# A change to a kernel

A Trainium2 kernel in raw Bass. Each change is traced through the code before it is run; then its result is given, and at the end why.

## The kernel

This version passes the check below. Parts that the changes do not touch are left out, as marked.

~~~python
import concourse.bass as bass
import numpy as np
from concourse import mybir
from contextlib import ExitStack
F32 = mybir.dt.float32
BF16 = mybir.dt.bfloat16
F32R = mybir.dt.float32r
ALU = mybir.AluOpType
ACT = mybir.ActivationFunctionType
AX = mybir.AxisListType.X
P = 128
NB, SEQ = 4, 256
QT = SEQ // P
TT_ = NB * QT
TOK = NB * SEQ
H = 16
DH0, DH1 = 64, 8
INNER = H * DH0
FF = 512
# ... lines 20 to 23 left out
def columns(sizes):
    at, n = {}, 0
    for name, size in sizes:
        at[name] = (n, n + size)
        n += size
    return at, n
W0, W0N = columns([("mod", 768), ("qkv", 3 * INNER), ("out", INNER), ("w1", FF), ("w2", FF)])
# ... lines 31 to 35 left out
COL, COLN = columns([("c", NB), ("b_mod", 6), ("b1", 4), ("t1b1", 1), ("t1b2", 2), ("t2b1", 1), ("t2b2", 2),
                     ("wn1", 1), ("wn2", 1), ("embb", 2), ("ng", 1), ("nb", 1), ("sng", 1), ("snb", 1), ("bk3", 1)])
ROW, ROWN = columns([("gates", 2 * P), ("b_out", P), ("b2", P), ("bqkv1", 3 * P), ("bo1", P), ("ni", P),
# ... lines 39 to 45 left out
TABLES = [("cos", QT * 2 * DH1), ("sin", QT * 2 * DH1), ("ident", P), ("blocks", P),
          ("sel", NB * P), ("inv_n", 11)]
def cond_seq_kernel(nc, x, w0, w1, w2, wa2, w3, col, row, adr, tab, out):
    ctx = ExitStack()
    with ctx:
        sems = {}
        def S(name):
            if name not in sems:
                sems[name] = ctx.enter_context(nc.semaphore(name))
            return sems[name]
        def sb(name, shape, dt=F32):
            return ctx.enter_context(nc.sbuf_tensor(name, shape, dt))
        w0s, w1s, w3s = sb("w0s", [P, W0N]), sb("w1s", [P, W1N]), sb("w3s", [P, W3N])
        w2s = sb("w2s", [P, W2N])
        wa2s = sb("wa2s", [AC, 6 * P])
        cols, rows = sb("cols", [P, COLN]), sb("rows", [P, ROWN])
        adrs = sb("adrs", [NB, ADRN])
        TAB, TABN = columns(TABLES)
        tabs = sb("tabs", [P, TABN])
        ident = tabs[:, slice(*TAB["ident"])]
# ... lines 66 to 68 left out
        def part(t, at, name, a=0, b=None):
            s, e = at[name]
            return t[:, s + a:(e if b is None else s + b)]
        xs = sb("xs", [P, TT_, P])
        xn = sb("xn", [P, TT_, P])
        tab_ = sb("tab_", [P, 2 * TT_, P])
        ta, tb = tab_[:, 0:TT_, :], tab_[:, TT_:2 * TT_, :]
        xT = sb("xT", [P, TOK])
        big = sb("big", [P, 4 * TOK])
        bns = sb("bns", [P, TT_, 6])
        mv = sb("mv", [P, TT_, 2])
        rstd = sb("rstd", [P, TT_])
        gates = sb("gates", [P, NB, 2, P])
# ... lines 82 to 86 left out
        silu_rep = big[:, 0:NB * P].rearrange("p (b d) -> p b d", b=NB)
        def views(area, *named):
            found, n = [], 0
            for shape in named:
                size = int(np.prod(shape))
                v = area[:, n:n + size]
                if len(shape) > 1:
                    names = "abc"[:len(shape)]
                    v = v.rearrange(f"p ({' '.join(names)}) -> p {' '.join(names)}",
                                    **{k: d for k, d in zip(names, shape)})
# ... lines 97 to 102 stand in the diff
        wsum = sb("wsum", [P, len(QUANT)])
        wclip = sb("wclip", [P, len(QUANT)])
        wscale = sb("wscale", [P, len(QUANT)])
        a4s = sb("a4s", [NB, 8])
        a4T = sb("a4T", [P, 6, NB], BF16)
        qmx = xn[:, 0, :]
        km = sb("km", [P, NB])
        ks = sb("ks", [P, NB])
        def placed(name, shape, dt=F32):
            return ctx_area.enter_context(nc.sbuf_tensor(name, shape, dt))
        with ExitStack() as ctx_area:
            qaT = placed("qaT", [P, 4, TOK], F32R)
            kaT = placed("kaT", [P, 4, TOK], F32R)
            kaM = placed("kaM", [P, H, SEQ], F32R)
            vpad = placed("vpad", [P, TOK + 96])
        vtm = vpad[:, 0:TOK].rearrange("p (t d) -> p t d", d=P)
        LAYER1_END = 8 * TOK + H * SEQ + TOK + 96
        AREA = H * SEQ + 8 * SEQ + QT * INNER + 3 * QT * SEQ + 2 * QT * SEQ + QT * INNER + 8 * SEQ
# ... lines 121 to 128 stand in the diff
        u3 = u3.rearrange("p h (j t d) -> p h j t d", j=3, t=4)
        hidn, = views(area[:, U_AT:], (TT_, FF))
        JUNK_AT = U_AT + TT_ * FF
        junk, qi, qiT, hq, hqT = views(areab[:, 2 * JUNK_AT:], (2, FF), (3, TT_, P), (3, TOK), (QT, FF), (2, 4, P))
        CTX_AT = JUNK_AT + (2 * FF + 2 * 3 * TOK + QT * FF + 2 * 4 * P) // 2
        ctx3, = views(area[:, CTX_AT:], (NB, P))
# ... lines 135 to 141 stand in the diff
        qka = big[:, :].rearrange("p (s i t d) -> p s i t d", s=2, i=2, t=QT)
        junk1, = views(tb[:, 4:8, :].rearrange("p t d -> p (t d)").bitcast(BF16), (2, FF))
        aT1 = [big[:, 3584:4096], xT[:, 512:1024]]
        a4 = big[0:NB, 0:3 * 2 * ADA].rearrange("p (a n) -> p a n", a=3)
        params = adrs[:, 0:OUT6]
        w2q = w0s[:, :].bitcast(BF16)[:, 0:W2N]
        wa2q = w0s[0:AC, :].bitcast(BF16)[:, W2N:W2N + 6 * P]
        bank = [ctx.enter_context(nc.psum_tensor(f"bank{i}", [P, 512], F32)) for i in range(8)]
        bankb = [b[:, :].bitcast(BF16) for b in bank]
        block = ctx.enter_context(nc.Block())
        def row_bc(r, n):
            return r.unsqueeze(1).to_broadcast([r.shape[0], n, r.shape[1]])
# ... lines 154 to 180 left out
            return [(lo, min(lo + 384, width)) for lo in range(0, width, 384)]
        WEAVE = {"wa0": 2, "wa1": 12, "wa2": 25, "wa3": 35, "wr": 47, "wa4": 49}
        OUT_STEP = 61
        USE, TOP, WORTH, SCALE, CLIP, TURN, TAKE, PRODUCT, RESULT = 1, 2, 3, 4, 5, 6, 7, 8, 9
        NH = NB * H
# ... lines 186 to 192 stand in the diff
            t = qka[:, b % 2, i].rearrange("p t (h r d) -> p (t h) r d", r=4, d=DH1)
            t = t[:, :, low::2, :] if i == 0 else t[:, :, 2 * low:2 * low + 2, :]
            return t.bitcast(dt) if dt is not F32 else t
        def masked_key(n):
            r, g, at = 32 * (n % 4), n % H // 4, n // H * SEQ
            return kaM[r:r + 32, n % H, :], kaT[r:r + 32, g, at:at + SEQ]
# ... lines 199 to 211 left out
        def _(sp):
            sp.dma_start(cols[:, :], col).then_inc(S("col_in"), 16)
            sp.dma_start(xs[:, :, :], x.rearrange("(t p) d -> p t d", p=P)).then_inc(S("x_in"), 16)
            sp.dma_start(part(w0s, W0, "mod"), w0[:, 0:768]).then_inc(S("wmod_in"), 16)
            sp.dma_start(tabs[:, :], tab).then_inc(S("tab_in"), 16)
            for i in range(3):
                lo, hi = 768 + i * INNER, 768 + (i + 1) * INNER
                sp.dma_start(w0s[:, lo:hi], w0[:, lo:hi]).then_inc(S(("wq0_in", "wk0_in", "wv0_in")[i]), 16)
            sp.dma_start(rows[:, :], row[0, :].partition_broadcast(P)).then_inc(S("row_in"), 16)
            sp.dma_start(w0s[:, 768 + 3 * INNER:W0N], w0[:, 768 + 3 * INNER:W0N]).then_inc(S("w0_in"), 16)
# ... lines 222 to 226 left out
            for half in range(2):
                sp.wait_ge(S("result"), half + 1)
                sp.dma_start(out[half * 512:(half + 1) * 512, :].rearrange("(t p) d -> p t d", p=P),
                             ta[:, half * 4:half * 4 + 4, :]).then_inc(S("out_stored"), 16)
            sp.wait_ge(S("out_stored"), 32)
        @block.gpsimd
# ... lines 233 to 245 stand in the diff
                n, (eps, width) = dev_index(tag), DEVIATIONS[tag]
                for half in which:
                    r = dev2[:, n, 4 * half:4 * half + 4]
                    if tag in STATS:
                        pool.wait_ge(S("stats"), nth(STATS, tag, half))
                        pool.tensor_scalar(r, mv[:, 4 * half:4 * half + 4, 1], eps, None, ALU.add
# ... lines 252 to 261 left out
            def whole_weights(name, lo=0, hi=None):
                j = QI[name]
                r = AC if name == "wa2" else P
                src = wa2s[:, :] if name == "wa2" else part(w2s, W2, name)
                dst = wa2q[:, :] if name == "wa2" else part(w2q, W2, name)
                src, dst = src[:, lo:hi], dst[:, lo:hi]
                pool.tensor_scalar(src, src, wscale[0:r, j:j + 1], MAGIC, ALU.mult, ALU.add).then_inc(S("wq_step"), 1)
                pool.wait_ge(S("wq_step"), steps[0] + 1)
                pool.tensor_scalar(src, src, MAGIC, 1.0, ALU.subtract, ALU.min).then_inc(S("wq_step"), 1)
# ... lines 271 to 296 left out
            for tag in list(DEVIATIONS)[2:]:
                if tag != "hh":
                    deviation(tag)
                else:
                    for t in range(TT_):
                        pool.wait_ge(S("m2_h"), t + 1)
                        pool.tensor_tensor(hidn[:, t, :], big[:, t * FF:(t + 1) * FF], part(rows, ROW, "nm2"),
                                           ALU.mult).then_inc(S("m2_hn"), 1)
# ... lines 305 to 307 left out
        def _(act):
            def acti(o, i, f, **kw):
                return nc.scalar.activation(o, i, f, **kw)
            act.wait_ge(S("col_in"), 16)
            acti(silu_c[:, :], part(cols, COL, "c"), ACT.Silu).then_inc(S("silu_c"), 1)
            def modulated(tag, half, scale, bias, f=ACT.Identity):
                act.wait_ge(S("normed_T"), nth(NORMS, tag, half))
                for b in (2 * half, 2 * half + 1):
                    acti(xT[:, b * SEQ:(b + 1) * SEQ], bank[6 + half][:, (b % 2) * SEQ:(b % 2 + 1) * SEQ],
                         f, scale=scale(b), bias=bias(b)).then_inc(S("xT"), 1)
            def squares(tag, half, src, into):
# ... lines 319 to 321 left out
                for t in half_of(half):
                    m = acti(into[:, half, (t % 4) * P:(t % 4 + 1) * P], src(t), ACT.Square,
                             accum_out=sq[:, n, t:t + 1])
                m.then_inc(S("squared"), 1)
            def core_exp(A, n, slot, half, gslot, hg, g=None):
                act.wait_ge(S(A.tag + "_max"), n + 1)
                act.wait_ge(S(A.tag + "_T"), n + 1)
                if g is not None:
                    act.wait_ge(S(A.tag + "_norm"), g + 1)
                for q in range(QT):
                    e = acti(A.prob[:, slot, q, :], bank[half][:, q * SEQ:(q + 1) * SEQ], ACT.Exp,
                             bias=nmax[:, half, q:q + 1], accum_out=rsum[:, gslot, q, hg:hg + 1])
                e.then_inc(S(A.tag + "_exp"), 1)
# ... lines 335 to 369 stand in the diff
                    r = AC if name == "wa2" else P
                    src = wa2s[:, :] if name == "wa2" else part(w2s, W2, name)
                    done = wsums[0]
                    if done:
                        act.wait_ge(S("wsum"), done)
                    acti(into[0:r, 0:src.shape[1]], src, ACT.Abs, accum_out=wsum[0:r, j:j + 1]).then_inc(S("wsum"), 1)
                    wsums[0] += 1
            wsums = [0]
            act.wait_ge(S("w2_in"), 32)
            act.wait_ge(S("wsum_zero"), 1)
            weight_sums(("wa4",), big[:, :].bitcast(BF16))
            act.wait_ge(S("t_mm"), 1)
            for i in range(2):
                acti(hid1[:, i, :], bank[3][:, 4 * i:4 * i + 4], ACT.Silu,
                     bias=part(cols, COL, ("t1b1", "t2b1")[i])).then_inc(S("hid1"), 1)
            weight_sums(("wa1", "wa3"), big[:, :].bitcast(BF16))
            act.wait_ge(S("wsum"), wsums[0])
            for half in range(2):
                modulated("n0b", half, lambda b: mod0[:, 4, b:b + 1], lambda b: mod0[:, 3, b:b + 1])
            for u in range(8):
                act.wait_ge(S("m0_hmm"), u + 1)
                j, half = u % 4, u // 4
                acti(big[:, j * TOK + half * 512:j * TOK + half * 512 + 512], bank[u][:, :], ACT.Gelu,
                     bias=part(cols, COL, "b1", j, j + 1)).then_inc(S("m0_h"), 1)
# ... lines 394 to 404 left out
            def high_parts(b):
                for i, x_ in enumerate((ta, tb)):
                    if b >= 2:
                        act.wait_ge(S("a1_part"), 4 * (b - 2) + 2 * (i + 1))
                    acti(hi_of(b, i), x_[:, b * QT:(b + 1) * QT, :].rearrange("p t (h d) -> p (t h) d", d=DH1)
                         .unsqueeze(2).to_broadcast([P, QT * H, 2, DH1]), ACT.Copy).then_inc(S("a1_hi"), 1)
# ... lines 411 to 420 left out
            acti(SRC["wa0"], SRC["wa0"], ACT.Silu).then_inc(S("silu_row"), 1)
            act.sem_inc(S("a1_exp"), 2)
            def ada_square(name):
                n, width = list(ADA_DEVIATIONS).index(name), ADA_DEVIATIONS[name]
                acti(a4[:, 1, 0:width], SRC[name], ACT.Square, accum_out=a4s[:, 2:3]).then_inc(S("ada_square"), 1)
# ... lines 426 to 431 left out
            def weave(i):
                if i == WEAVE["wa2"] - 1:
                    act.wait_ge(S("ada_piece"), ada_pieces("wa2"))
                    acti(a4[:, 0, 0:ADA], a4[:, 2, 0:ADA], ACT.Silu).then_inc(S("silu_row"), 1)
# ... lines 436 to 451 left out
            def take_outputs(half):
                act.wait_ge(S("a1_aTmm"), half + 1)
                acti(aT1[half], bank[6][:, :], ACT.Copy).then_inc(S("a1_aT"), 1)
# ... lines 455 to 457 left out
            for n in range(NH):
# ... lines 459 to 461 left out
                if n + H < NH:
                    dst, src = masked_key(n + H)
                    acti(dst, src, ACT.Copy).then_inc(S("a1_kM"), 1)
# ... lines 465 to 483 left out
            def turned(k):
                name, half = WHOLE[k]
                act.wait_ge(S("whole_T"), k + 1)
                acti(qiT[:, PLACE[name], half * 512:half * 512 + 512], bankb[6 + k % 2][:, 0:512],
                     ACT.Copy).then_inc(S("whole_Ts"), 1)
# ... lines 489 to 533 left out
            def hidden_squares(t):
# ... lines 535 to 537 left out
                m = acti(junk[:, t % 2, :], big[:, t * FF:(t + 1) * FF], ACT.Square,
                         accum_out=sq[:, dev_index("hh"), t:t + 1])
                m.then_inc(S("m2_square"), 1)
                if t % 4 == 3:
                    act.wait_ge(S("m2_square"), t + 1)
                    act.sem_inc(S("squared"), 1)
            def hidden_turned(t):
                act.wait_ge(S("m2_hqT"), t + 1)
                acti(hqT[:, t % 2, :, :], bankb[t % 2][:, 0:512], ACT.Copy).then_inc(S("m2_hqTs"), 1)
            act.wait_ge(S("squared"), 2 * len(SQUARED) - 2)
            for t in range(2 * TT_):
                if t < TT_:
                    act.wait_ge(S("m2_mm"), t + 1)
                    acti(big[:, t * FF:(t + 1) * FF], bank[2 * (t % 2) + 2][:, :], ACT.Silu,
                         scale=am2[:, t // 4, 0, t % 4:t % 4 + 1]).then_inc(S("m2_silu"), 1)
# ... lines 553 to 563 left out
            for half in range(2):
                act.wait_ge(S("l3_kmm"), half + 1)
                acti(fT[:, half * 512:half * 512 + 512], bank[half][:, :], ACT.Identity,
                     bias=part(cols, COL, "bk3")).then_inc(S("l3_k"), 1)
            for b in range(NB):
                act.wait_ge(S("l3_kmax"), b // 2 + 1)
                acti(fT[:, b * SEQ:(b + 1) * SEQ], fT[:, b * SEQ:(b + 1) * SEQ], ACT.Exp, bias=km[:, b:b + 1],
                     accum_out=ks[:, b:b + 1]).then_inc(S("l3_kexp"), 1)
            def exp_queries(half):
                act.wait_ge(S("l3_qsub"), half + 1)
                h4 = slice(4 * half, 4 * half + 4)
                acti(ta[:, h4, :], ta[:, h4, :], ACT.Exp).then_inc(S("l3_qexp"), 1)
            exp_queries(0)
            for half in range(2):
                act.wait_ge(S("l3_kT"), half + 1)
                acti(tb[:, 4 * half:4 * half + 4, :], two(half), ACT.Copy).then_inc(S("l3_kt"), 1)
            exp_queries(1)
            for half in range(2):
                act.wait_ge(S("l3_qT"), half + 1)
                acti(xT[:, half * 512:half * 512 + 512], bank[3 + half][:, :], ACT.Copy).then_inc(S("l3_q"), 1)
                act.wait_ge(S("l3_y"), half + 1)
                acti(ta[:, 4 * half:4 * half + 4, :], two(half), ACT.Copy).then_inc(S("l3_ys"), 1)
# ... lines 586 to 588 left out
        def _(pe):
            mm = nc.tensor.matmul
# ... lines 591 to 612 left out
            def scores(A, n, half, queries, keys):
                pe.wait_ge(S(A.tag + "_exp"), n + 1)
                for q in range(QT):
                    m = mm(bank[half][:, q * SEQ:(q + 1) * SEQ], queries(q), keys, start=True, stop=True)
                m.then_inc(S(A.tag + "_S"), 1)
            def turn(A, n, slot, half):
                pe.wait_ge(S(A.tag + "_exp"), n + 3)
                pe.wait_ge(S(A.tag + "_pT"), n + 1)
                for k in range(QT):
                    for q in range(QT):
                        m = nc.tensor.transpose(bank[2 + half][:, k * SEQ + q * P:k * SEQ + (q + 1) * P],
                                                A.prob[:, slot, q, k * P:(k + 1) * P], ident)
                m.then_inc(S(A.tag + "_T"), 1)
            def values(A, n, half, gslot, hg, v, g=None):
                pe.wait_ge(S(A.tag + "_pT"), n + 3)
                if g is not None:
                    pe.wait_ge(S(A.tag + "_norm"), g + 1)
                for q in range(QT):
                    o = q * SEQ + hg * A.dh
                    for k in range(QT):
                        m = mm(bank[4 + gslot][:, o:o + v(k).shape[1]], A.pT[:, half, k, q * P:(q + 1) * P], v(k),
# ... lines 634 to 723 stand in the diff
                       start=True, stop=True)
            m.then_inc(S("t_mm"), 1)
            pe.wait_ge(S("hid1"), 2)
            for i in range(2):
                for half in range(2):
                    m = mm(bank[4][:, 8 * i + 4 * half:8 * i + 4 * half + 4],
                           part(w1s, W1, ("t1w2", "t2w2")[i], half * P, (half + 1) * P), hid1[:, i, :],
                           start=True, stop=True)
            pe.wait_ge(S("w3_in"), 16)
            for half in range(2):
# ... lines 734 to 740 stand in the diff
                pe.wait_ge(S(ready[0]), ready[1])
                for t in half_of(half):
                    for j in range(4):
                        m = mm(two(to)[:, t % 4, :], big[:, j * TOK + t * P:j * TOK + (t + 1) * P],
                               part(w, at, name, j * P, (j + 1) * P), start=(j == 0), stop=(j == 3))
                m.then_inc(S(tag), 1)
            for u in range(8):
                j, half = u % 4, u // 4
                pe.wait_ge(S("xT"), NB + (4 if u >= 4 else 2))
# ... lines 750 to 757 left out
            pe.sem_inc(S("a1_T"), 3)
            pe.sem_inc(S("a1_PV"), 2)
            normed_T("n1a", 0)
            for t in range(TT_):
                if t % QT == 0:
                    pe.wait_ge(S("xT"), 2 * NB + t // QT + 1)
# ... lines 764 to 773 left out
            mm(bank[4][:, 0:len(QUANT)], ones[:, :], wsum[:, :], start=True, stop=True).then_inc(S("wsum_mm"), 1)
# ... lines 775 to 811 left out
            def turn_outputs(half):
                pe.wait_ge(S("a1_norm"), 2 + 8 * (half + 1))
                for t in half_of(half):
                    m = nc.tensor.transpose(two(6)[:, t % 4, :], att1[:, t, :], ident)
                m.then_inc(S("a1_aTmm"), 1)
# ... lines 817 to 822 left out
            for i in range(NH + 3):
                if i < NH:
                    g, at = i % H // 4, i // H * SEQ
                    if i < H:
                        pe.wait_ge(S("a1_kM0"), i + 1)
                    else:
                        pe.wait_ge(S("a1_kM"), i - H + 1)
# ... lines 830 to 856 left out
            for u in range(16):
                half, j, up = u // 8, (u % 8) // 2, u % 2
                if u in (0, 8):
                    pe.wait_ge(S("xT"), 3 * NB + 2 * half + 2)
# ... lines 861 to 990 left out
        def _(dve):
            V = nc.vector
            chain = [0]
            def link(ins):
                chain[0] = chain[0] + 1
                ins.then_inc(S("dve_step"), 1)
                dve.wait_ge(S("dve_step"), chain[0])
            def tt(o, a, b, op=ALU.mult):
                return V.tensor_tensor(o, a, b, op)
            def ts(o, a, s1, s2, op0, op1=ALU.bypass):
                return V.tensor_scalar(o, a, s1, s2, op0, op1) if s2 is not None else V.tensor_scalar(o, a, s1, None, op0)
            def by_tile(v):
                return v.unsqueeze(2).to_broadcast([P, v.shape[1], P])
            def mark(ins):
                chain[0] += 1
                ins.then_inc(S("dve_step"), 1)
                return chain[0]
            def after(step):
                dve.wait_ge(S("dve_step"), step)
# ... lines 1010 to 1056 left out
            def worths(tag, half, at, n, weight, step):
# ... lines 1058 to 1065 left out
                V.scalar_tensor_tensor(a, a, 1.0 / 127.0, wclip[:, QI[weight]:QI[weight] + n].unsqueeze(2)
                                       .to_broadcast([P, n, 4]), ALU.mult, ALU.mult).then_inc(S("l2_scale"), 1)
# ... lines 1068 to 1073 left out
            def residual(half, src, at, j, ready, n):
# ... lines 1075 to 1080 left out
                tt(xs[:, h4, :], xs[:, h4, :], ta[:, h4, :], ALU.add).then_inc(S("x_ready"), 1)
            V.memset(wsum[:, :], 0.0).then_inc(S("wsum_zero"), 1)
            dve.wait_ge(S("silu_c"), 1)
            V.tensor_copy(silu_rep[:, :, :], silu_c[:, :].unsqueeze(2).to_broadcast([P, NB, P])).then_inc(S("silu_rep"), 1)
# ... lines 1085 to 1091 left out
            ts(rstd[:, :], mv[:, :, 1], 1e-5, None, ALU.add).then_inc(S("n0a_stats"), 1)
# ... lines 1093 to 1098 left out
            V.tensor_copy(identb[:, :], ident).then_inc(S("identb"), 1)
# ... lines 1100 to 1102 left out
            ts(mod0[:, 1:5:3, :], mod0[:, 1:5:3, :], 1.0, None, ALU.add).then_inc(S("mod0"), 1)
# ... lines 1104 to 1110 left out
            def top(A, n, half):
                dve.wait_ge(S(A.tag + "_S"), n + 1)
                V.tensor_reduce(nmax[:, half, :], bank[half][:, :].rearrange("p (q k) -> p q k", q=QT), AX,
                                ALU.max, negate=True).then_inc(S(A.tag + "_max"), 1)
            def take(A, n, half):
                dve.wait_ge(S(A.tag + "_T"), n + 4)
                dve.wait_ge(S(A.tag + "_PV"), n + 1)
                V.tensor_copy(A.pT[:, half, :, :].rearrange("p k q -> p (k q)"),
                              bank[2 + half][:, :]).then_inc(S(A.tag + "_pT"), 1)
            def normalise(A, g, n, gslot, dst):
                dve.wait_ge(S(A.tag + "_PV"), n + 3)
                V.reciprocal(rrec[:, :, :], rsum[:, gslot, :, :]).then_inc(S(A.tag + "_rrec"), 1)
                dve.wait_ge(S(A.tag + "_rrec"), g + 1)
                w = 4 * A.dh
                for q in range(QT):
                    m = tt(dst(q).rearrange("p (h d) -> p h d", d=A.dh),
# ... lines 1127 to 1175 stand in the diff
            link(tt(ada1[:, 0:2, :], bank[4][:, 0:8].rearrange("p (j b) -> p j b", b=NB),
                    part(cols, COL, "t1b2").unsqueeze(2).to_broadcast([P, 2, NB]), ALU.add))
            link(tt(ada1[:, 2:4, :], bank[4][:, 8:16].rearrange("p (j b) -> p j b", b=NB),
                    part(cols, COL, "t2b2").unsqueeze(2).to_broadcast([P, 2, NB]), ALU.add))
            for i, w in ((0, "wn1"), (2, "wn2")):
                link(ts(ada1[:, i, :], ada1[:, i, :], 1.0, part(cols, COL, w), ALU.add, ALU.mult))
            link(tt(emb3[:, :, :], bank[4][:, 16:24].rearrange("p (j b) -> p j b", b=NB),
                    part(cols, COL, "embb").unsqueeze(2).to_broadcast([P, 2, NB]), ALU.add))
            link(ts(emb3[:, 0, :], emb3[:, 0, :], 1.0, None, ALU.add))
            link(V.scalar_tensor_tensor(emb3[:, 1, :], emb3[:, 0, :], part(cols, COL, "snb"), emb3[:, 1, :],
                                        ALU.mult, ALU.add))
            ts(emb3[:, 0, :], emb3[:, 0, :], part(cols, COL, "sng"), None, ALU.mult).then_inc(S("ada_cols"), 1)
            def mlp_out(half):
# ... lines 1189 to 1194 left out
                tt(xs[:, h4, :], xs[:, h4, :], ta[:, h4, :], ALU.add).then_inc(S("x_ready"), 1)
# ... lines 1196 to 1198 left out
            for s in ("a1_pT", "a1_norm"):
                dve.sem_inc(S(s), 2)
# ... lines 1201 to 1233 left out
            V.reciprocal(wscale[:, :], wclip[:, :]).then_inc(S("wscale"), 1)
            dve.wait_ge(S("a1_taken"), 4 * NB)
            dve.wait_ge(S("kaM_zero"), 2)
            def first_key(n):
                dst, src = masked_key(n)
                V.tensor_copy(dst, src).then_inc(S("a1_kM0"), 1)
# ... lines 1240 to 1247 left out
            def weave(i):
                for n, name in enumerate(ADA_NAMES):
# ... lines 1250 to 1256 left out
                    if s == USE:
# ... lines 1258 to 1260 left out
                        V.scalar_tensor_tensor(row, SRC[name], a4s[:, 2:3], part(adrs, ADR, "na" + name[2]),
                                               ALU.mult, ALU.mult).then_inc(S("ada_row"), 1)
# ... lines 1263 to 1269 left out
                    if s == SCALE:
                        dve.wait_ge(S("ada_worth"), n + 1)
                        ts(row, row, a4s[:, 4:5], MAGIC, ALU.mult, ALU.add).then_inc(S("ada_row"), 1)
                    if s == CLIP:
                        dve.wait_ge(S("ada_row"), 3 * n + 2)
                        ts(row, row, MAGIC + 127.0, MAGIC - 128.0, ALU.min, ALU.max).then_inc(S("ada_row"), 1)
                    if s == TAKE:
                        dve.wait_ge(S("ada_qT"), n + 1)
                        ts(a4T[0:r, 0:chs, :], bank[6][0:r, 0:4 * chs].rearrange("p (c b) -> p c b", b=NB), MAGIC, None,
                           ALU.subtract).then_inc(S("ada_qTs"), 1)
# ... lines 1280 to 1288 left out
                if i == WEAVE["wr"] + USE:
                    dve.wait_ge(S("ada_rstd"), 5)
                    V.scalar_tensor_tensor(SRC["wa4"], SRC["wr"], a4s[:, 2:3], part(adrs, ADR, "wr"), ALU.mult,
                                           ALU.mult).then_inc(S("ada_src"), 1)
# ... lines 1293 to 1446 left out
            for half in range(2):
                dve.wait_ge(S("l3_k"), half + 1)
                V.tensor_reduce(km[:, 2 * half:2 * half + 2],
                                fT[:, half * 512:half * 512 + 512].rearrange("p (b t) -> p b t", b=2), AX, ALU.max,
                                negate=True).then_inc(S("l3_kmax"), 1)
# ... lines 1452 to 1456 left out
            for half in range(2):
                hs = heads_of(half)
                for t in half_of(half):
                    dve.wait_ge(S("l3_qv"), t // 2 * 2 + 2)
                    src = bank[2 + t // 2][:, (t % 2) * 2 * P:(t % 2 + 1) * 2 * P]
# ... lines 1462 to 1491 left out
def shape_tables():
    at, n = columns(TABLES)
# ... lines 1494 to 1500 left out
    scale = np.float32(DH1) ** np.float32(-0.5)
# ... lines 1502 to 1514 left out
def kernel(**inputs):
# ... lines 1516 to 1535 left out
    rows = np.concatenate([bm[2 * P:3 * P], bm[5 * P:], L(0, "b_out"), L(0, "b2"), L(1, "bq"), L(1, "bk"),
# ... lines 1537 to 1549 left out
~~~

## The check

Each version is built for the chip and then run in the instruction-level simulator with its race detector on. The run must end, and the outputs must be finite and agree with the reference within bounds. A version can fail by a data race, a semaphore race, a deadlock, NaN or inf, wrong values, a read of memory that it has not written, or a refusal by the build. The simulator fills memory that was never written with NaN and refuses most reads of bytes that still belong to an earlier tile.

## Change 1, to the kernel above

~~~diff
--- before.py
+++ after.py
@@ -97,6 +97,7 @@
                 found.append(v)
                 n += size
             return found
+        nmax0, rsum0, rrec0 = sb("nmax0", [P, 4, QT]), sb("rsum0", [P, 4, QT]), sb("rrec0", [P, 4, QT])
         nmax = sb("nmax", [P, 2, QT])
         rsum = sb("rsum", [P, 2, QT, 4])
         rrec = sb("rrec", [P, QT, 4])
@@ -121,8 +122,12 @@
         area = sb("area", [P, AREA])
         areab = area[:, :].bitcast(BF16)
         qk, turned = views(area[:, LAYER1_END:], (2, 2 * P), (2 * P,))
-        kTm, qT, vs, prob, pT, att, aT = views(
-            area[:, :], (H, SEQ), (8, SEQ), (QT, INNER), (3, QT, SEQ), (2, QT, SEQ), (QT, INNER), (8, SEQ))
+        qT, kT, vs, pT = views(area[:, :], (2, 8 * SEQ), (2, 8 * SEQ), (2, QT * INNER), (4, QT * SEQ))
+        prob, aT = views(big[:, :], (4, QT * SEQ), (8 * SEQ,))
+        qT, kT = (v.rearrange("p s (c k) -> p s c k", c=8) for v in (qT, kT))
+        vs = vs.rearrange("p s (k d) -> p s k d", k=QT)
+        pT, prob = (v.rearrange("p s (k q) -> p s k q", k=QT) for v in (pT, prob))
+        aT = aT.rearrange("p (c q) -> p c q", c=8)
         par, fT, fTm = views(area[:, :], (NB, OUT6), (TOK,), (TT_, P))
         U_AT = NB * OUT6 + TOK + TT_ * P
         u3, = views(area[:, U_AT:], (2, 3 * 4 * P))
@@ -135,7 +140,7 @@
         NORMS_AT = CTX_AT + NB * P
         dev2, sq, top2, am2, qs = views(area[:, NORMS_AT:], (11, TT_), (11, TT_), (2, 12), (2, 12), (2, 12))
         top2, am2, qs = (v.rearrange("p h (j t) -> p h j t", j=3) for v in (top2, am2, qs))
-        xTb, yb, xf = tb[:, 0:QT, :].rearrange("p a b -> p (a b)"), tb[:, 4:4 + QT, :], tb[:, 6:6 + QT, :]
+        yb = tb[:, 4:4 + QT, :]
         att1 = xn
         pT1 = xT[:, :].rearrange("p (s k q) -> p s k q", s=2, k=QT)
         prob1 = tab_[:, 0:12, :].rearrange("p (s q a) d -> p s q (a d)", s=3, q=QT)
@@ -186,7 +191,26 @@
         class Core:
             def __init__(self, tag, dh, prob, pT):
                 self.tag, self.dh, self.prob, self.pT = tag, dh, prob, pT
-        A0, A1 = Core("a0", DH0, prob, pT), Core("a1", DH1, prob1, pT1)
+        A1 = Core("a1", DH1, prob1, pT1)
+        PAIRS = NB * H // 2
+        UNITS = 12
+        UNIT_STEP = [(0, 1), (2, 3), (), (4, 5), (6, 7), (8, 9), (10,), (11,)]
+        def unit_bank(i):
+            return 4 + i % 4 if i < 8 else 7
+        def unit_taken(i):
+            b, j = i // UNITS, i % UNITS
+            if j < 4:
+                return "a0_qv", 8 * b + j + 1
+            if j < 8:
+                return "a0_k", 4 * b + j - 3
+            return "a0_qv", 8 * b + j - 3
+        def step_units(s):
+            b, j = s // 8 + 1, s % 8
+            if s < 2:
+                first = [8 + 2 * s, 9 + 2 * s]
+            else:
+                first = []
+            return first + [b * UNITS + u for u in UNIT_STEP[j]] if b < NB else first
         def ada_pieces(name):
             return sum(len(splits(ADA_SHAPE[n][2])) for n in ADA_NAMES[:ADA_NAMES.index(name)])
         def parts_of(b, i, low, dt):
@@ -233,13 +257,23 @@
         def _(pool):
             pool.memset(halves[:, :], -0.5).then_inc(S("const"), 1)
             pool.memset(ones[:, :], 1.0).then_inc(S("const"), 1)
-            pool.memset(kTm[:, :, :], 0.0).then_inc(S("kTm_zero"), 1)
             pool.wait_ge(S("const"), 2)
             pool.wait_ge(S("n0a_stats"), 1)
             pool.tensor_tensor(rstd[:, :], rstd[:, :], halves[:, 0:TT_], ALU.pow).then_inc(S("n0a_rstd"), 1)
-            with pool.Fori(0, NB) as b:
+            def normalised(p):
+                pool.wait_ge(S("a0_rec"), p + 1)
+                for n in (2 * p, 2 * p + 1):
+                    pool.tensor_tensor(prob[:, n % 4], prob[:, n % 4],
+                                       rrec0[:, n % 4, :].unsqueeze(2).to_broadcast([P, QT, SEQ]), ALU.mult
+                                       ).then_inc(S("a0_nrm"), 1)
+            def batch_rstd(b):
                 pool.wait_ge(S("a0_variance"), b + 1)
                 pool.tensor_tensor(rstd[:, 0:QT], rstd[:, 0:QT], halves[:, 0:QT], ALU.pow).then_inc(S("a0_rstd"), 1)
+            for p in range(PAIRS):
+                normalised(p)
+                if p % 8 == 2 and p > 8:
+                    batch_rstd(p // 8 - 1)
+            batch_rstd(NB - 1)
             pool.memset(vpad[:, TOK:], 0.0).then_inc(S("kaM_zero"), 1)
             pool.memset(kaM[:, :, :].bitcast(F32), 0.0).then_inc(S("kaM_zero"), 1)
             def deviation(tag, which=(0, 1)):
@@ -335,35 +369,43 @@
             act.wait_ge(S("mod0"), 1)
             for half in range(2):
                 modulated("n0a", half, lambda b: mod0[:, 1, b:b + 1], lambda b: mod0[:, 0, b:b + 1])
-            act.sem_inc(S("a0_exp"), 2)
-            act.wait_ge(S("xT"), NB)
-            act.wait_ge(S("kTm_zero"), 1)
-            with act.Fori(0, NB) as b:
-                acti(xTb[:, :], xT[:, bass.ds(b * SEQ, SEQ)], ACT.Copy).then_inc(S("a0_xTb"), 1)
-                for u in range(4):
-                    act.wait_ge(S("a0_qmm"), b * 4 + u + 1)
-                    acti(qT[:, 2 * u:2 * u + 2, :], bank[6 + u % 2][:, :], ACT.Copy,
-                         scale=float(DH0) ** -0.5).then_inc(S("a0_q"), 1)
-                for u in range(4):
-                    act.wait_ge(S("a0_kmm"), b * 4 + u + 1)
-                    acti(kTm[64:P, 4 * u + 1:4 * u + 4:2, :], bank[6 + u % 2][64:P, :].rearrange("p (c k) -> p c k", c=2),
-                         ACT.Copy).then_inc(S("a0_k_odd"), 1)
-                def take_values(u):
-                    act.wait_ge(S("a0_vmm"), b * 4 + u + 1)
-                    acti(vs[:, u // 2, (u % 2) * 512:(u % 2 + 1) * 512], bank[6 + u % 2][:, :],
-                         ACT.Copy).then_inc(S("a0_v"), 1)
-                def take_turned(u):
-                    act.wait_ge(S("a0_aTmm"), b * 4 + u + 1)
-                    acti(aT[:, 2 * u:2 * u + 2, :], bank[6 + u % 2][:, :], ACT.Copy).then_inc(S("a0_aT"), 1)
-                for h in range(H):
-                    core_exp(A0, b * H + h, h % 3, h % 2, (h // 4) % 2, h % 4, b * 4 + h // 4 if h % 4 == 0 else None)
-                    if h < 2:
-                        take_values(2 * h)
-                        take_values(2 * h + 1)
-                    if h in (10, 14):
-                        take_turned((h - 10) // 4)
-                for u in (2, 3):
-                    take_turned(u)
+            def take_unit(i):
+                b, j = i // UNITS, i % UNITS
+                act.wait_ge(S("a0_unit"), i + 1)
+                src = bank[unit_bank(i)][:, :]
+                if j < 4:
+                    acti(qT[:, b % 2, 2 * j:2 * j + 2, :], src.rearrange("p (c q) -> p c q", c=2), ACT.Copy,
+                         scale=float(DH0) ** -0.5).then_inc(S("a0_qv"), 1)
+                elif j >= 8:
+                    u = j - 8
+                    acti(vs[:, b % 2, u // 2, u % 2 * 512:(u % 2 + 1) * 512], src, ACT.Copy).then_inc(S("a0_qv"), 1)
+            def exponents(n):
+                act.wait_ge(S("a0_max"), n + 1)
+                if n >= 4:
+                    act.wait_ge(S("a0_T"), n - 3)
+                for q in range(QT):
+                    e = acti(prob[:, n % 4, q, :], bank[n % 4][:, q * SEQ:(q + 1) * SEQ], ACT.Exp,
+                             bias=nmax0[:, n % 4, q:q + 1], accum_out=rsum0[:, n % 4, q:q + 1])
+                e.then_inc(S("a0_exp"), 1)
+            def take_outputs0(p):
+                act.wait_ge(S("a0_PV"), p + 1)
+                acti(aT[:, p % 8, :], bank[6][:, 0:SEQ], ACT.Copy).then_inc(S("a0_aT"), 1)
+            for u in range(4):
+                take_unit(u)
+            for s in range(PAIRS + 2):
+                units = step_units(s)
+                for i in units[0:1]:
+                    take_unit(i)
+                if s < PAIRS:
+                    exponents(2 * s)
+                for i in units[1:2]:
+                    take_unit(i)
+                if s < PAIRS:
+                    exponents(2 * s + 1)
+                for i in units[2:]:
+                    take_unit(i)
+                if s >= 2:
+                    take_outputs0(s - 2)
             def weight_sums(names, into):
                 for name in names:
                     j = QI[name]
@@ -634,90 +676,96 @@
                                start=(k == 0), stop=(k == QT - 1))
                 m.then_inc(S(A.tag + "_PV"), 1)
             pe.wait_ge(S("identb"), 1)
-            pe.sem_inc(S("a0_T"), 3)
-            pe.sem_inc(S("a0_PV"), 2)
-            with pe.Fori(0, NB) as b:
-                pe.wait_ge(S("a0_xTb"), b + 1)
-                pe.wait_ge(S("wq0_in"), 16)
-                for u in range(4):
-                    if u >= 2:
-                        pe.wait_ge(S("a0_q"), b * 4 + u - 1)
+            def unit(i):
+                b, j = i // UNITS, i % UNITS
+                if i < 8:
+                    pe.wait_ge(S("xT"), (1, 1, 2, 4)[i % 4])
+                else:
+                    pe.wait_ge(S("xT"), b + 1)
+                if i >= 4:
+                    pe.wait_ge(S(unit_taken(i - 4 if i < 8 else i - 1)[0]), unit_taken(i - 4 if i < 8 else i - 1)[1])
+                if j == 1 and b:
+                    pe.wait_ge(S("a0_y"), b - 1)
+                to, rhs = bank[unit_bank(i)], xT[:, b * SEQ:(b + 1) * SEQ]
+                if j < 8:
+                    pe.wait_ge(S("wq0_in" if j < 4 else "wk0_in"), 16)
                     for cc in range(2):
-                        c = 2 * u + cc
-                        m = mm(bank[6 + u % 2][:, cc * SEQ:(cc + 1) * SEQ], part(w0s, W0, "qkv", c * P, (c + 1) * P),
-                               xTb[:, :], start=True, stop=True)
-                    m.then_inc(S("a0_qmm"), 1)
-                pe.wait_ge(S("wk0_in"), 16)
-                for u in range(4):
-                    if u < 2:
-                        pe.wait_ge(S("a0_q"), b * 4 + u + 3)
-                    else:
-                        pe.wait_ge(S("a0_k"), b * 4 + u - 1)
-                        pe.wait_ge(S("a0_k_odd"), b * 4 + u - 1)
-                    for cc in range(2):
-                        c = 2 * u + cc
-                        m = mm(bank[6 + u % 2][:, cc * SEQ:(cc + 1) * SEQ],
-                               part(w0s, W0, "qkv", INNER + c * P, INNER + (c + 1) * P), xTb[:, :],
+                        at = (j // 4) * INNER + (2 * (j % 4) + cc) * P
+                        m = mm(to[:, cc * SEQ:(cc + 1) * SEQ], part(w0s, W0, "qkv", at, at + P), rhs,
                                start=True, stop=True)
-                    m.then_inc(S("a0_kmm"), 1)
-                def head_scores(i):
-                    scores(A0, b * H + i, i % 2, lambda q: qT[:, i // 2, q * P:(q + 1) * P], kTm[:, i, :])
-                pe.wait_ge(S("a0_k"), b * 4 + 1)
-                pe.wait_ge(S("a0_k_odd"), b * 4 + 1)
-                for i in range(2):
-                    pe.wait_ge(S("a0_y"), b * 2 + i + 1)
-                    head_scores(i)
-                pe.wait_ge(S("wv0_in"), 16)
-                for u in range(4):
-                    if u < 2:
-                        pe.wait_ge(S("a0_k"), b * 4 + u + 3)
-                        pe.wait_ge(S("a0_k_odd"), b * 4 + u + 3)
-                    else:
-                        pe.wait_ge(S("a0_v"), b * 4 + u - 1)
-                    m = mm(bank[6 + u % 2][:, :], xTb[:, (u // 2) * P:(u // 2 + 1) * P],
-                           part(w0s, W0, "qkv", 2 * INNER + (u % 2) * 512, 2 * INNER + (u % 2 + 1) * 512),
+                else:
+                    pe.wait_ge(S("wv0_in"), 16)
+                    u = j - 8
+                    m = mm(to[:, :], xT[:, b * SEQ + u // 2 * P:b * SEQ + (u // 2 + 1) * P],
+                           part(w0s, W0, "qkv", 2 * INNER + u % 2 * 512, 2 * INNER + (u % 2 + 1) * 512),
                            start=True, stop=True)
-                    m.then_inc(S("a0_vmm"), 1)
-                def turn_outputs(u):
-                    if u < 2:
-                        pe.wait_ge(S("a0_v"), b * 4 + u + 3)
-                    else:
-                        pe.wait_ge(S("a0_aT"), b * 4 + u - 1)
-                    pe.wait_ge(S("a0_norm"), b * 4 + u + 3)
-                    for cc in range(2):
-                        for q in range(QT):
-                            m = nc.tensor.transpose(bank[6 + u % 2][:, cc * SEQ + q * P:cc * SEQ + (q + 1) * P],
-                                                    att[:, q, (2 * u + cc) * P:(2 * u + cc + 1) * P], ident)
-                    m.then_inc(S("a0_aTmm"), 1)
-                for i in range(2, H + 3):
-                    if i < H:
-                        head_scores(i)
-                    if 2 <= i < H + 2:
-                        h = i - 2
-                        turn(A0, b * H + h, h % 3, h % 2)
-                    if i >= 3:
-                        h = i - 3
-                        if i == 3:
-                            pe.wait_ge(S("a0_v"), b * 4 + 4)
-                        values(A0, b * H + h, h % 2, (h // 4) % 2, h % 4, lambda k: vs[:, k, h * DH0:(h + 1) * DH0],
-                               b * 4 + h // 4 if h % 4 == 0 else None)
-                    if i in (9, 13, 17):
-                        turn_outputs((i - 9) // 4)
-                def result(units):
+                m.then_inc(S("a0_unit"), 1)
+            def pair_scores(p):
+                b, c = p // 8, p % 8
+                pe.wait_ge(S("a0_qv"), 8 * b + c // 2 + 1)
+                pe.wait_ge(S("a0_k"), 4 * b + c // 2 + 1)
+                if p >= 2:
+                    pe.wait_ge(S("a0_exp"), 2 * p - 2)
+                for q in range(QT):
+                    for a in range(2):
+                        r = slice(a * DH0, (a + 1) * DH0)
+                        m = mm(bank[(2 * p + a) % 4][:, q * SEQ:(q + 1) * SEQ], qT[r, b % 2, c, q * P:(q + 1) * P],
+                               kT[r, b % 2, c, :], start=True, stop=True)
+                        if q == QT - 1:
+                            m.then_inc(S("a0_S"), 1)
+            def turn0(n):
+                pe.wait_ge(S("a0_nrm"), n + 1)
+                if n < 4:
+                    pe.wait_ge(S("a0_k"), 4)
+                if n >= 2:
+                    pe.wait_ge(S("a0_pT"), n - 1)
+                for k in range(QT):
                     for q in range(QT):
-                        for c in range(2 * units[0], 2 * units[-1] + 2):
-                            m = mm(bank[q][:, 0:P], aT[:, c, q * P:(q + 1) * P],
-                                   part(w0s, W0, "out", c * P, (c + 1) * P), start=(c == 0), stop=(c == 7))
-                        if 3 in units:
-                            m.then_inc(S("a0_ymm"), 1)
+                        m = nc.tensor.transpose(bank[4 + n % 2][:, k * SEQ + q * P:k * SEQ + (q + 1) * P],
+                                                prob[:, n % 4, q, k * P:(k + 1) * P], ident)
+                m.then_inc(S("a0_T"), 1)
+            def pair_values(p):
+                b, c = p // 8, p % 8
+                pe.wait_ge(S("a0_pT"), 2 * p + 2)
+                pe.wait_ge(S("a0_qv"), 8 * b + 8)
+                if p >= 1:
+                    pe.wait_ge(S("a0_aT"), p)
+                for k in range(QT):
+                    for a in range(2):
+                        n = 2 * p + a
+                        m = mm(bank[6][a * DH0:(a + 1) * DH0, 0:SEQ], vs[:, b % 2, k, (2 * c + a) * DH0:(2 * c + a + 1) * DH0],
+                               pT[:, n % 4, k, :], start=(k == 0), stop=(k == QT - 1))
+                m.then_inc(S("a0_PV"), 1)
+            def result(b):
                 pe.wait_ge(S("w0_in"), 16)
-                pe.wait_ge(S("a0_aT"), b * 4 + 2)
-                result((0, 1))
-                turn_outputs(3)
-                pe.wait_ge(S("a0_aT"), b * 4 + 3)
-                result((2,))
-                pe.wait_ge(S("a0_aT"), b * 4 + 4)
-                result((3,))
+                pe.wait_ge(S("a0_aT"), 8 * b + 8)
+                before = min((b + 1) * UNITS + 3, NB * UNITS - 1)
+                pe.wait_ge(S(unit_taken(before)[0]), unit_taken(before)[1])
+                for q in range(QT):
+                    for c in range(8):
+                        m = mm(bank[7][:, q * P:(q + 1) * P], aT[:, c, q * P:(q + 1) * P],
+                               part(w0s, W0, "out", c * P, (c + 1) * P), start=(c == 0), stop=(c == 7))
+                m.then_inc(S("a0_ymm"), 1)
+            for i in range(8):
+                unit(i)
+            for s in range(PAIRS + 3):
+                units = step_units(s)
+                if s < PAIRS:
+                    pair_scores(s)
+                for i in units[0:1]:
+                    unit(i)
+                if 1 <= s <= PAIRS:
+                    turn0(2 * s - 2)
+                for i in units[1:2]:
+                    unit(i)
+                if 1 <= s <= PAIRS:
+                    turn0(2 * s - 1)
+                for i in units[2:]:
+                    unit(i)
+                if s % 8 == 2 and s > 8:
+                    result(s // 8 - 1)
+                if 2 <= s < PAIRS + 2:
+                    pair_values(s - 2)
             pe.wait_ge(S("w1_in"), 16)
             for i in range(2):
                 m = mm(bank[3][:, 4 * i:4 * i + 4], part(w1s, W1, ("t1w1", "t2w1")[i]), part(cols, COL, "c"),
@@ -734,7 +782,7 @@
                 m = mm(bank[4][:, 16 + 4 * half:20 + 4 * half], part(w3s, W3, "emb", half * P, (half + 1) * P),
                        silu_c[:, :], start=True, stop=True)
             m.then_inc(S("cond_mm"), 1)
-            pe.wait_ge(S("a0_y"), 2 + NB * QT)
+            pe.wait_ge(S("a0_y"), NB)
             normed_T("n0b", 0)
             normed_T("n0b", 1)
             def down_half(tag, w, at, name, half, to, ready):
@@ -1127,49 +1175,72 @@
                            bank[4 + gslot][:, q * SEQ:q * SEQ + w].rearrange("p (h d) -> p h d", d=A.dh),
                            rrec[:, q, :].unsqueeze(2).to_broadcast([P, 4, A.dh]))
                 m.then_inc(S(A.tag + "_norm"), 1)
-            for s in ("a0_pT", "a0_norm", "a0_y"):
-                dve.sem_inc(S(s), 2)
-            dve.wait_ge(S("kTm_zero"), 1)
-            with dve.Fori(0, NB) as b:
-                for u in range(4):
-                    dve.wait_ge(S("a0_kmm"), b * 4 + u + 1)
-                    src = bank[6 + u % 2][:, :].rearrange("p (c k) -> p c k", c=2)
-                    V.tensor_copy(kTm[0:64, 4 * u:4 * u + 3:2, :], src[0:64, :, :]).then_inc(S("a0_k"), 1)
-                for i in range(H + 4):
-                    if i < H:
-                        top(A0, b * H + i, i % 2)
-                    if 2 <= i < H + 2:
-                        take(A0, b * H + i - 2, i % 2)
-                    if i >= 4 and i % 4 == 3:
-                        g = i // 4 - 1
-                        normalise(A0, b * 4 + g, b * H + 4 * g + 3, g % 2,
-                                  lambda q: att[:, q, g * 4 * DH0:(g + 1) * 4 * DH0])
+            def take_keys(i):
+                b, j = i // UNITS, i % UNITS
+                if 4 <= j < 8:
+                    dve.wait_ge(S("a0_unit"), i + 1)
+                    V.tensor_copy(kT[:, b % 2, 2 * (j - 4):2 * (j - 4) + 2, :].rearrange("p c k -> p (c k)"),
+                                  bank[unit_bank(i)][:, :]).then_inc(S("a0_k"), 1)
+            def top0(n):
+                dve.wait_ge(S("a0_S"), n + 1)
+                V.tensor_reduce(nmax0[:, n % 4, :], bank[n % 4][:, :].rearrange("p (q k) -> p q k", q=QT), AX,
+                                ALU.max, negate=True).then_inc(S("a0_max"), 1)
+            def take0(n):
+                dve.wait_ge(S("a0_T"), n + 1)
+                if n >= 4:
+                    dve.wait_ge(S("a0_PV"), n // 2 - 1)
+                V.tensor_copy(pT[:, n % 4].rearrange("p k q -> p (k q)"), bank[4 + n % 2][:, :]).then_inc(S("a0_pT"), 1)
+            def worth0(p):
+                dve.wait_ge(S("a0_exp"), 2 * p + 2)
+                if p >= 2:
+                    dve.wait_ge(S("a0_nrm"), 2 * p - 2)
+                at = 2 * p % 4
+                V.reciprocal(rrec0[:, at:at + 2, :], rsum0[:, at:at + 2, :]).then_inc(S("a0_rec"), 1)
+            def batch_out(b):
+                dve.wait_ge(S("a0_ymm"), b + 1)
+                after(mark(tt(yb[:, :, :], bank[7][:, 0:QT * P].rearrange("p (q d) -> p q d", q=QT),
+                              row_bc(part(rows, ROW, "b_out"), QT), ALU.add).then_inc(S("a0_y"), 1)))
+                link(tt(yb[:, :, :], yb[:, :, :], row_bc(gates[:, b, 0, :], QT)))
+                xb = xs[:, b * QT:(b + 1) * QT, :]
+                link(tt(xb, xb, yb[:, :, :], ALU.add))
                 for q in range(QT):
-                    dve.wait_ge(S("a0_ymm"), b * 2 + q + 1)
-                    tt(yb[:, q, :], bank[q][:, 0:P], part(rows, ROW, "b_out"), ALU.add).then_inc(S("a0_y"), 1)
-                dve.wait_ge(S("a0_y"), b * 2 + 4)
-                tt(yb[:, :, :], yb[:, :, :], gates[:, bass.ds(b, 1), 0, :].to_broadcast([P, QT, P])).then_inc(S("a0_gated"), 1)
-                dve.wait_ge(S("a0_gated"), b + 1)
-                xb = xs[:, bass.ds(b * QT, QT), :]
-                tt(xf[:, :, :], xb, yb[:, :, :], ALU.add).then_inc(S("a0_x"), 1)
-                def x_tile(t, q):
-                    return t[:, bass.ds(b * QT + q, 1), :]
-                dve.wait_ge(S("a0_x"), b + 1)
-                tt(x_tile(xs, 0), x_tile(xs, 0), yb[:, 0:1, :], ALU.add)
-                for q in range(QT):
-                    m = V.bn_stats(bns[:, q, :], xf[:, q, :])
-                m.then_inc(S("a0_bn"), 1)
-                dve.wait_ge(S("a0_bn"), b + 1)
-                tt(x_tile(xs, 1), x_tile(xs, 1), yb[:, 1:2, :], ALU.add)
+                    m = V.bn_stats(bns[:, q, :], xs[:, b * QT + q, :])
+                link(m)
                 for q in range(QT):
                     m = V.bn_aggr(mv[:, q, :], bns[:, q, :])
-                m.then_inc(S("a0_stats"), 1)
-                dve.wait_ge(S("a0_stats"), b + 1)
+                link(m)
                 ts(rstd[:, 0:QT], mv[:, 0:QT, 1], 1e-5, None, ALU.add).then_inc(S("a0_variance"), 1)
+            def batch_normed(b):
                 dve.wait_ge(S("a0_rstd"), b + 1)
                 for q in range(QT):
-                    m = ts(x_tile(xn, q), xf[:, q:q + 1, :], mv[:, q, 0:1], rstd[:, q:q + 1], ALU.subtract, ALU.mult)
+                    t = b * QT + q
+                    m = ts(xn[:, t, :], xs[:, t, :], mv[:, q, 0:1], rstd[:, q:q + 1], ALU.subtract, ALU.mult)
                 m.then_inc(S("a0_normed"), 1)
+            for i in range(4, 8):
+                take_keys(i)
+            for s in range(PAIRS + 3):
+                units = step_units(s)
+                if s < PAIRS:
+                    top0(2 * s)
+                for i in units[0:1]:
+                    take_keys(i)
+                if s < PAIRS:
+                    top0(2 * s + 1)
+                if 1 <= s <= PAIRS:
+                    take0(2 * s - 2)
+                for i in units[1:2]:
+                    take_keys(i)
+                if 1 <= s <= PAIRS:
+                    take0(2 * s - 1)
+                for i in units[2:]:
+                    take_keys(i)
+                if s < PAIRS:
+                    worth0(s)
+                if s % 8 == 2 and s > 8:
+                    batch_out(s // 8 - 1)
+                if s % 8 == 3 and s > 8:
+                    batch_normed(s // 8 - 1)
+            batch_normed(NB - 1)
             dve.wait_ge(S("a0_normed"), NB)
             dve.sem_inc(S("normed"), 2)
             dve.wait_ge(S("cond_mm"), 1)
~~~

### Trace

1. The diff in order.
 - New SBUF `nmax0`, `rsum0`, `rrec0`, each [P, 4, 2] F32.
 - `area` is re-carved into `qT`, `kT`, `vs` (two slots each) and `pT` (four slots). `prob` and `aT` move to `big`. `kTm` and `att` go.
 - `xTb` and `xf` go, and `yb` stays in `tb`.
 - Schedule helpers arrive: `UNITS`, `UNIT_STEP`, `unit_bank`, `unit_taken`, `step_units`.
 - Pool: the `kTm` memset goes. `normalised` (semaphores `a0_rec`, `a0_nrm`) and `batch_rstd` arrive.
 - ACT: `take_unit`, `exponents` and `take_outputs0` replace the Fori (`a0_unit`, `a0_qv`, `a0_exp`, `a0_aT`).
 - PE: `unit`, `pair_scores`, `turn0`, `pair_values` and `result` use banks 4-7, 0-3, 4-5, 6 and 7. The later `a0_y` wait becomes NB.
 - DVE: `take_keys`, `top0`, `take0`, `worth0`, `batch_out`, `batch_normed`.

2. Space. `AREA` = 4096 + 2048 + 2048 + 1536 + 1024 + 2048 + 2048 = 14848 columns. The new views take 4096 + 4096 + 4096 + 2048 = 14336, which fits. In `big`, `prob` takes 2048 and `aT` takes 2048, exactly 4 * TOK = 4096. The new tensors add 3 * 8 * 4 = 96 bytes per partition, so the growth is small.

3. Operands. `pair_scores` runs two row tiles (partitions 0-63 and 64-127). Do they share a bank? For p = 0 the banks are 0 and 1, for p = 1 they are 2 and 3. The Trainium skill warns that different row tiles may not write one PSUM bank at once, and these do not. `pair_values` writes bank 6 at partitions 0-63 and 64-127, which are column tiles in different quadrants, each accumulating over k with its own `start`. The has_written bits belong to a bank and quadrant, so neither start clears the other's. Pool's `normalised` touches only SBUF.

4. First units against the norm turn banks. `modulated` reads bank 6 for batches 0 and 1, and bank 7 for batches 2 and 3. Unit 2 writes bank 6 after `xT` >= 2, and unit 3 writes bank 7 after `xT` >= 4. Units 0 and 1 write banks 4 and 5 after `xT` >= 1. Any earlier users of banks 4 and 5 would be in left-out lines. Units 4 to 7 wait `unit_taken(i - 4)`, that is `a0_qv` 1 to 4, so each bank's Q reader has finished before the overwrite.

5. Counters of the takes. ACT increments `a0_qv` for j < 4 and for j >= 8. Within batch 0 the values are 1-4 for units 0-3 and 5-8 for units 8-11. DVE increments `a0_k` 1-4 for units 4-7. These match `unit_taken` if the units are taken in numeric order. Is the issue order numeric?

6. Run `step_units` by hand.
 - s = 0: b = 1, j = 0, `first = [8, 9]`, `UNIT_STEP[0] = (0, 1)`. The conditional covers the whole sum, so the list is [8, 9, 12, 13].
 - s = 1: first = [10, 11], `UNIT_STEP[1] = (2, 3)`, list [10, 11, 14, 15].
 - s = 2: empty. s = 3: [16, 17]. s = 7: [23].
 - s = 8: b = 2, j = 0, list [24, 25]. s = 24 and later: b = 4, list empty.
 From s = 3 on the order is numeric. In the first two steps units 12 and 13 come before 10 and 11. The two sides have to be checked against that order.

7. PE at s = 0. The prologue issued units 0-7, so `a0_unit` reaches 8. `pair_scores(0)` needs `a0_qv` >= 1 and `a0_k` >= 1, both reachable. `unit(8)` waits `unit_taken(7)` = `a0_k` >= 4, met by DVE's `take_keys(4..7)`; `a0_unit` becomes 9. `unit(9)` waits `unit_taken(8)` = `a0_qv` >= 5; after it `a0_unit` is 10. Then `for i in units[2:]: unit(i)` calls `unit(12)`. It waits `xT` >= 2, met, and `unit_taken(i - 1)` with i - 1 = 11: b = 0, j = 11, so `"a0_qv", 8 * b + j - 3` = 8.

8. ACT at s = 0. After `take_unit(0..3)`, `a0_qv` is 4. `take_unit(8)` waits `a0_unit` >= 9, giving `a0_qv` 5. `exponents(0)` waits `a0_max` >= 1, which `top0(0)` supplies. `take_unit(9)` waits `a0_unit` >= 10, giving `a0_qv` 6. `exponents(1)` passes after `top0(1)`. Then `take_unit(12)` waits `act.wait_ge(S("a0_unit"), i + 1)` = 13.

9. Can either side move? PE stands before unit 12 with `a0_unit` at 10 and needs `a0_qv` 8. ACT has raised `a0_qv` to 6, and its next two increments past that need `a0_unit` 13. The missing values 7 and 8 would have come from units 10 and 11, which PE issues only at s = 1, behind unit 12. Does another engine raise either name? `a0_unit` is incremented only in `unit`, and `a0_qv` only in `take_unit`. Both names are new with this diff, so unchanged left-out lines have no use for them, and no `sem_inc` seeds either in the printed hunks. Each engine's waits block its own later instructions, so the cycle is closed on every schedule.

10. The other engines at that point. DVE passes `top0(0)`, `top0(1)` and `worth0(0)` (`a0_exp` >= 2), has no keys in [8, 9, 12, 13], then waits for `a0_S` >= 3 at s = 1. Pool normalises n = 0 and 1, then waits `a0_rec` >= 2. SP waits for `result`. None feeds `a0_qv` or `a0_unit`.

11. Is something bad reached before the stall? `exponents(0)` writes `prob` slot 0 = `big[:, 0:512]`, the bytes of `silu_rep`. Its matmul readers come earlier on PE than the scores, and `a0_max` follows `a0_S`. The Trainium skill says matmuls complete in program order, so that reuse is ordered. Pool rewrites `prob` slots 0 and 1 after `a0_rec` 1, which DVE raised after `a0_exp` 2, so both exponentials have landed. `worth0(0)` reads `rsum0` behind the same wait. `top0(0)` and `exponents(0)` meet in bank 0 through `a0_S` then `a0_max`. No fault shows in these first steps.

12. Later places, briefly. `batch_out` chains `yb` and `xs` with `link`. `batch_rstd` follows `a0_variance`, and `result` waits for the last taker of bank 7. None of this is reached.

13. Weighing. The certain fault is the stall between PE's `unit(12)`, needing `a0_qv` 8, and ACT's `take_unit(12)`, needing `a0_unit` 13. It lies in the first step of the pair loop and depends on no timing. The remaining risk to the forecast is an earlier conflict on banks 4 or 5 with left-out lines. The run is expected to stop in a deadlock.

Verdict before the run: it deadlocks (chance of passing: 2 in 100).

### Result

The version was refused by the build.

~~~text
AssertionError: I-4585: 2 semaphore updates (a0_y, dve_step) on one instruction; bass accepts 1. The compiler would reject dve_step. Put dve_step on a later instruction.
  line 1038, in cond_seq_kernel: @block.vector
  line 1240, in _: batch_out(s // 8 - 1)
  line 1201, in batch_out: after(mark(tt(yb[:, :, :], bank[7][:, 0:QT * P].rearrange("p (q d) -> p q d", q=QT),
  line 1054, in mark: ins.then_inc(S("dve_step"), 1)
~~~

## Trying a fix

The build refuses I-4585 for two updates, `a0_y` and `dve_step`. The new first statement of `batch_out` attaches `then_inc(S("a0_y"), 1)` and hands that instruction to `mark`, which adds `dve_step`. The patch keeps `a0_y`, which the PE needs, and orders the next `yb` read by `a0_y` >= b + 1. No other printed instruction in the change has this slip.
Two stalls stand behind it. Steps 6 to 9 found unit 12 issued before units 10 and 11, so all four leading units go into step 0. Unit 25 (b = 2, j = 1, s = 8) waits for `a0_y` 1, which needs `result(0)` at s = 10. The first bank 7 unit after that result is j = 4 at s = 11, where the wait belongs.

~~~diff
--- before.py
+++ after.py
@@ -207,6 +207,6 @@
         def step_units(s):
             b, j = s // 8 + 1, s % 8
-            if s < 2:
-                first = [8 + 2 * s, 9 + 2 * s]
+            if s < 1:
+                first = [8, 9, 10, 11]
             else:
                 first = []
@@ -685,5 +685,5 @@
                 if i >= 4:
                     pe.wait_ge(S(unit_taken(i - 4 if i < 8 else i - 1)[0]), unit_taken(i - 4 if i < 8 else i - 1)[1])
-                if j == 1 and b:
+                if j == 4 and b > 1:
                     pe.wait_ge(S("a0_y"), b - 1)
                 to, rhs = bank[unit_bank(i)], xT[:, b * SEQ:(b + 1) * SEQ]
@@ -1199,6 +1199,7 @@
             def batch_out(b):
                 dve.wait_ge(S("a0_ymm"), b + 1)
-                after(mark(tt(yb[:, :, :], bank[7][:, 0:QT * P].rearrange("p (q d) -> p q d", q=QT),
-                              row_bc(part(rows, ROW, "b_out"), QT), ALU.add).then_inc(S("a0_y"), 1)))
+                tt(yb[:, :, :], bank[7][:, 0:QT * P].rearrange("p (q d) -> p q d", q=QT),
+                   row_bc(part(rows, ROW, "b_out"), QT), ALU.add).then_inc(S("a0_y"), 1)
+                dve.wait_ge(S("a0_y"), b + 1)
                 link(tt(yb[:, :, :], yb[:, :, :], row_bc(gates[:, b, 0, :], QT)))
                 xb = xs[:, b * QT:(b + 1) * QT, :]
~~~

Each instruction in `batch_out` now carries one update, and its read after write stays ordered. Units run in numeric order: step 0 issues 8 to 13, step 1 issues 14 and 15, matching every `a0_unit` and `a0_qv` count. Units 28 and 40 wait for results already issued. The remaining risk is reuse of `big` by the `wa4` sums, whose width is left out, and of early banks used in left-out lines. A pass is more likely than not. Chance of passing: 71 in 100.

The patched version failed with a data race.

~~~text
RaceCondition: Single-core race (core 0)
READ(big) without proper synchronization with prior op WRITE(big) which is Activation instruction #198, but this READ is only synchronized with Activation instructions through #197.
Prior Instruction I-798 : ACT Activation wait:S[wsum_zero]>=1 out=[dt.bfloat16@big_set:[[8192, 128], [1, 4608]], dt.float32@wsum_set+4:[[11, 128], [1, 1]]] in=[dt.float32@w2s_set+2048:[[8704, 128], [1, 4608]], 0, 1, 0] func=ActivationFunctionType.Abs  update:S[wsum]++1
Current Instruction I-2698 :  PE Matmult wait:S[a0_qv]>=32 out=[dt.float32@bank7_set:[[512, 128], [1, 128]]] in=[dt.float32@w0s_set+3840:[[5888, 128], [1, 128]], dt.float32@big_set+2048:[[4096, 128], [1, 128]]] start_tensor_calc=True stop_tensor_calc=False tile_size=(128, 128) tile_position=(0, 0) 
~~~

### A second try, on top of the first

The first try's causes held: the build accepts the kernel and the run gets past the unit order and the `a0_y` wait. Another fault that they hid now shows. I-798 is ACT's `weight_sums(("wa4",), big[:, :].bitcast(BF16))`, which writes 4608 bf16 columns, that is 2304 F32 columns of `big`. I-2698 is the first matmul of `result(3)`, waiting for `a0_qv` >= 32 and reading 128 columns at `big_set+2048`, which is `aT` chunk 0. The change moved `aT` to `big[:, 2048:4096]`, so the sums overwrite its first 256 columns. After `take_outputs0(31)` ACT waits only for `w2_in` and `wsum_zero`, neither of which follows `result(3)`. ACT has to wait for the last `a0_ymm`, at count NB. The sums of `wa1` and `wa3` already wait for `t_mm`, which PE raises after `result(3)`.

~~~diff
--- before.py
+++ after.py
@@ -420,4 +420,5 @@
             act.wait_ge(S("w2_in"), 32)
             act.wait_ge(S("wsum_zero"), 1)
+            act.wait_ge(S("a0_ymm"), NB)
             weight_sums(("wa4",), big[:, :].bitcast(BF16))
             act.wait_ge(S("t_mm"), 1)
~~~

`a0_ymm` reaches NB at the last matmul of `result(3)`, so the sums then follow every PE read of `aT` and `prob`. No stall follows: `result(3)` needs `a0_aT` 32 and `a0_qv` 32, both raised by ACT before this wait. No tensor is added. What remains is a further fault in the later phases, where left-out lines may reuse banks, `tb` or `area` under the new timing, or a mismatch in values. A pass is likely. Chance of passing: 80 in 100.

The patched version passed the check.

The run confirms the four hunks together, in the simulator only; the patched version was not run on a chip. The first try's run lacked only the `a0_ymm` hunk, so that hunk is shown to remove the race. The other three were only run together, so the moved `a0_y` wait is not proven by itself. The first try says that each instruction in `batch_out` carries one update; it should say at most one, since the first `bn_stats` and the first `bn_aggr` of a batch carry none. The patch cures the faults. It gives up the overlap of the `wa4` sums with `result(3)`, and step 0 now issues four leading units instead of two. In `result`, `before` could still be made to name the last unit on the bank: for b = 0 it names unit 15, not 27, though another wait keeps the order.

## Why change 1 failed

A compute instruction carries at most one semaphore update, and `mark` always adds one. The removed `yb` additions carried `a0_y` alone, and `dve.wait_ge(S("a0_y"), b * 2 + 4)` ordered the next read.

The second fault has its own rule: a write has to be ordered after the last read of the old bytes, and between two engines that takes a wait, direct or through other waits. Before the change `aT` lay in `area`, so the early sums of `wa4` in `big` met no reader of `aT` there.

On a chip. The build refuses this version, so no program exists and nothing reaches a chip.

The trace in hindsight. Step 12 went wrong. It says "`batch_out` chains `yb` and `xs` with `link`" and never quotes the first instruction, which is passed to `mark` with an update already on it.

Step 12 is right that `result` waits for the last taker of bank 7, but for b = 0 `before` is not what does it: unit 27, issued at s = 9, is the last to use the bank ahead of `result(0)`. The wait on `a0_aT` >= 8 covers it, because ACT issues `take_unit(27)` before `take_outputs0(7)` in the same step. The patched version leaves `before` as it was and passes.

The deadlock of steps 7 to 9 recounts correctly, but it needs a built program. It was mended together with the refusal, so no run showed it. The trace missed the stall at unit 25, which waits at s = 8 for a `result(0)` that the same PE queue issues at s = 10. No run showed that one either.

Step 2 checked that `prob` and `aT` fit `big`, but not who else writes `big`. The printed line `weight_sums(("wa4",), big[:, :].bitcast(BF16))` writes it right after the last outputs are taken, and the first try's run reported the race. Step 13 ranked only run-time faults, although a build refusal is met first.

To carry over. When a change wraps instructions in helpers such as `mark` or `link` that call `then_inc`, check that the wrapped instruction carries no update already. Do this before tracing any run-time order, because the build refuses the second update. When a change moves a view into a shared buffer, look as well for every other user of that buffer on the same bytes, and for what orders it against the reads and writes of the view.
